# Head-tail and first-head rescheduling in a fused GAT and SAGE kernel: last-head sums in two pieces, scratch placement, earlier start of the aggregation, mask split in head 0

A Trainium2 kernel in raw Bass, reviewed for correctness before it was run.

## The reference

~~~python
import numpy as np
import jax
import jax.numpy as jnp
def _softmax(x, axis=-1):
    return jax.nn.softmax(x, axis=axis)
def _gelu(x):
    return jax.nn.gelu(x, approximate=True)
def _silu(x):
    return jax.nn.silu(x)
def _sigmoid(x):
    return jax.nn.sigmoid(x)
def _layernorm(x, axis=-1, eps=1e-5):
    m = jnp.mean(x, axis=axis, keepdims=True)
    v = jnp.var(x, axis=axis, keepdims=True)
    return (x - m) / jnp.sqrt(v + eps)
def _scatter_add(tgt, idx, src, axis=0):
    return tgt.at[idx].add(src)
def _segment_sum(src, seg, n):
    return jax.ops.segment_sum(src, seg, n)
kernel_name = 'mk_adj_resnorm_d2_adj_512_10e2f9'
def setup_inputs(seed: int = 0):
    np.random.seed(seed)
    _w = jnp.asarray
    def _rec_inputs():
        import jax
        import jax.numpy as jnp
        _gk = jax.random.key(seed)
        x = -0.0005207 + 1.001 * jax.random.normal(jax.random.fold_in(_gk, 1), (16, 1024, 512), jnp.float32)
        _w = (1.0 + jnp.arange(1024, dtype=jnp.float32)) ** -0.5
        _w = _w / _w.mean()
        _pij = jnp.clip(0.015625 * _w[:, None] * _w[None, :], 0.0, 1.0)
        _a = jax.random.uniform(jax.random.fold_in(_gk, 2), (16, 1024, 1024)) < _pij
        _a = jnp.logical_or(_a, jnp.eye(1024, dtype=bool))
        _af = _a.astype(jnp.float32)
        adj = _af
        return x, adj
    x, adj = _rec_inputs()
    def _L0_gnn_setup():
        import jax, jax.numpy as jnp
        import numpy as np
        N = 4096
        F_IN = 512
        UNITS = 64
        HEADS = 8
        NEG_BIG = -10000000000.0
        key = jax.random.key(seed)
        ks = jax.random.split(key, 7)
        X = jax.random.normal(ks[0], (1, N, F_IN), dtype=jnp.float32)
        A = (jax.random.uniform(ks[1], (1, N, N)) < 0.008).astype(jnp.float32)
        A = jnp.maximum(A, jnp.eye(N, dtype=jnp.float32)[None])
        glorot = lambda k, shp: jax.random.uniform(k, shp, jnp.float32, -1.0, 1.0) * jnp.sqrt(6.0 / (shp[-2] + shp[-1]))
        W = glorot(ks[2], (HEADS, F_IN, UNITS))
        b = jnp.zeros((HEADS, UNITS), dtype=jnp.float32)
        a_self = glorot(ks[3], (HEADS, UNITS, 1))[..., 0]
        a_neigh = glorot(ks[4], (HEADS, UNITS, 1))[..., 0]
        return {'X': X, 'A': A, 'W': W, 'b': b, 'a_self': a_self, 'a_neigh': a_neigh}
    _L0_gnn_all = _L0_gnn_setup()
    _L0_gnn_in = {k: v for k, v in _L0_gnn_all.items() if k in ('W', 'b', 'a_self', 'a_neigh', )}
    del _L0_gnn_all
    def _L1_gnn_setup():
        import jax, jax.numpy as jnp
        import numpy as np
        EPS = 1e-06
        key = jax.random.key(seed)
        k1, k2, k3 = jax.random.split(key, 3)
        B, N, F, O = (8, 4096, 512, 512)
        x = jax.random.normal(k1, (B, N, F), dtype=jnp.float32)
        adj = jax.random.uniform(k2, (B, N, N), dtype=jnp.float32)
        W = jax.random.normal(k3, (O, 2 * F), dtype=jnp.float32) * (1.0 / np.sqrt(2 * F))
        return {'x': x, 'adj': adj, 'W': W}
    _L1_gnn_all = _L1_gnn_setup()
    _L1_gnn_in = {k: v for k, v in _L1_gnn_all.items() if k in ('W', )}
    del _L1_gnn_all
    return {
        "x": x,
        "adj": adj,
        "L0_gnn_W": _L0_gnn_in["W"],
        "L0_gnn_b": _L0_gnn_in["b"],
        "L0_gnn_a_self": _L0_gnn_in["a_self"],
        "L0_gnn_a_neigh": _L0_gnn_in["a_neigh"],
        "L1_gnn_W": _L1_gnn_in["W"],
    }
def reference(x, adj, L0_gnn_W, L0_gnn_b, L0_gnn_a_self, L0_gnn_a_neigh, L1_gnn_W):
    import jax
    import jax.numpy as jnp
    def _L0_gnn_ref(X, A, W, b, a_self, a_neigh):
        import jax, jax.numpy as jnp
        import numpy as np
        N = 4096
        F_IN = 512
        UNITS = 64
        HEADS = 8
        NEG_BIG = -10000000000.0
        feats = jnp.einsum('bnf,hfu->bhnu', X, W)
        e_self = jnp.einsum('bhnu,hu->bhn', feats, a_self)
        e_neigh = jnp.einsum('bhnu,hu->bhn', feats, a_neigh)
        dense = e_self[..., :, None] + e_neigh[..., None, :]
        dense = jax.nn.leaky_relu(dense, negative_slope=0.2)
        dense = dense + NEG_BIG * (1.0 - A[:, None, :, :])
        att = jax.nn.softmax(dense, axis=-1)
        out = jnp.einsum('bhij,bhju->bhiu', att, feats) + b[None, :, None, :]
        out = out.transpose(0, 2, 1, 3).reshape(X.shape[0], X.shape[1], HEADS * UNITS)
        return jax.nn.relu(out)
    def _L1_gnn_ref(x, adj, W):
        import jax, jax.numpy as jnp
        import numpy as np
        EPS = 1e-06
        deg = jnp.sum(adj, axis=-1, keepdims=True)
        agg = jnp.einsum('bij,bjf->bif', adj, x) / jnp.maximum(deg, EPS)
        cat = jnp.concatenate([x, agg], axis=2)
        out = jnp.einsum('bnf,of->bno', cat, W)
        return jax.nn.relu(out)
    x = _layernorm(x + _L0_gnn_ref(x, adj, L0_gnn_W, L0_gnn_b, L0_gnn_a_self, L0_gnn_a_neigh), axis=-1)
    x = _layernorm(x + _L1_gnn_ref(x, adj, L1_gnn_W), axis=-1)
    return x
_drawn_inputs = setup_inputs
def setup_inputs(seed=0):
    import zlib
    import numpy as np
    out = dict(_drawn_inputs(seed))
    spreads = {'L0_gnn_b': (0.0, 0.1)}
    factors = {}
    for name, (base, spread) in spreads.items():
        noise = np.random.default_rng([zlib.crc32(name.encode()), seed]).standard_normal(out[name].shape)
        drawn = base * np.exp(spread * noise) if base else spread * noise
        out[name] = jnp.asarray(drawn.astype(out[name].dtype))
    for name, factor in factors.items():
        out[name] = (out[name] * factor).astype(out[name].dtype)
    return out
~~~

## The kernel before

This version passed the check below.

Parts that the change does not touch are left out, as marked.

~~~python
from contextlib import ExitStack
import concourse.bass as bass
from concourse import mybir
F32 = mybir.dt.float32
F32R = mybir.dt.float32r
BF16 = mybir.dt.bfloat16
F16 = mybir.dt.float16
ALU = mybir.AluOpType
ACT = mybir.ActivationFunctionType
AX = mybir.AxisListType
P = 128
LN_EPS = 1e-5
DEG_EPS = 1e-6
SLOPE = 0.2
STEP = 2.0 ** 100
X1_SCALE = 2.0 ** 11
MASK_SLOTS = 6
STEP_SLOTS = 3
PARTS = 3
class Signal:
    def __init__(self, sem, per_batch):
        self.sem, self.per_batch = sem, per_batch
# ... lines 23 to 25 left out
def gat_sage_kernel(nc, x, adj, gat_w, gat_b, gat_self, gat_neigh, sage_w, out):
    B, N, D = x.shape
    H, _, U = gat_w.shape
    T = N // P
    KC = D // P
    HALF = T // 2
    U1 = U + 1
    HU = H * U
    SC = 2 * H
    BANK = 512
    TPB = BANK // P
    QPB = 3
    GROUPS = (T + QPB - 1) // QPB
    lower_by, made = {}, [0, 0]
    for h in range(H):
        for jt in range(T):
            by_pool = jt in (1, 4) or (jt == 6 and h < H - 1)
            made[by_pool] += 1
            lower_by[h, jt] = by_pool, made[by_pool]
    NDVE, NPOOL = made
    AGG_BANKS = ((0, 1, 2, 6), (7, 3, 0, 1))
    O1_BANKS = (4, 6)
    FIRST, SECOND = slice(0, HALF), slice(HALF, T)
    CHAIN = 5 + 4 * T
    with ExitStack() as ctx:
        def sb(name, shape, dt):
            return ctx.enter_context(nc.sbuf_tensor(name, shape, dt))
        def sem(name):
            return ctx.enter_context(nc.semaphore(name))
# ... lines 55 to 62 left out
        wah_wide = sb("wah_wide", [P, (KC - 1) * SC + P], F32R)
        wal_wide = sb("wal_wide", [P, (KC - 1) * SC + P], F32R)
        wah, wal = (w[:, 0:KC * SC].rearrange("p (c n) -> p c n", c=KC) for w in (wah_wide, wal_wide))
        w1h = sb("w1h", [P, 2 * KC, D], F32R)
        w1l = sb("w1l", [P, 2 * KC, D], F32R)
        xs = sb("xs", [P, T, D], F32)
        x1_parts = sb("x1_parts", [P, 2, T, D], F16)
        x1h, x1l = x1_parts[:, 0], x1_parts[:, 1]
        pool32 = x1_parts[:, :, :, :].rearrange("p k t d -> p (k t d)").bitcast(F32)
        def head_buffer(k):
            return pool32[:, k * 2 * T * U1:(k + 1) * 2 * T * U1].rearrange("p (k t u) -> p k t u", k=2, t=T)
        val32 = head_buffer(0)
        weighted = head_buffer(1).rearrange("p k t u -> p (k t u)").rearrange("p (t k u) -> p t k u", k=2, u=U1)
        feat = sb("feat", [P, T, H, U1], F32)
        trh = sb("trh", [P, KC, HALF * P], F32R)
        trl = sb("trl", [P, KC, HALF * P], F32R)
        adj_nat = sb("adj_nat", [P, 2, N], F32)
        adj_bf = sb("adj_bf", [P, 2, N], BF16)
        adj_t = sb("adj_t", [P, T, N], BF16)
        sc_row = sb("sc_row", [SC, N], F32)
        sc_hl = sb("sc_hl", [48, N], F32R)
        s_bc = sb("s_bc", [P, N], F32)
# ... lines 85 to 87 left out
        mask = sb("mask", [P, 2, MASK_SLOTS, N], BF16)
        val = sb("val", [P, 2, PARTS, 2, T, U1], BF16)
        sc_nat = sb("sc_nat", [P, T, SC], F32)
        nmax16 = sb("nmax16", [SC, 1], F32)
# ... lines 92 to 99 left out
        qry_w = sb("qry_w", [P, 2, T, H], F32)
        rden = sb("rden", [P, T, H], F32)
        z = s_bc[:, :].rearrange("p (s d) -> p s d", s=2)
        stats = sb("stats", [P, 2, 6], F32)
# ... lines 104 to 123 left out
        bank = [ctx.enter_context(nc.psum_tensor(f"bank{k}", [P, BANK], F32)) for k in range(6)]
        pair = ctx.enter_context(nc.psum_tensor("pair", [P, 2 * BANK], F32))
# ... lines 126 to 161 left out
        val_f32 = signal("val_f32", 2 * H)
        val_p0 = signal("val_p0", H + 1)
        val_rest0 = signal("val_rest0", 2)
        val_rest = signal("val_rest", H - 1)
        val_p1 = signal("val_p1", H + 1)
        val_p2 = signal("val_p2", H + 1)
        sums_ps = signal("sums_ps", H * GROUPS)
        weighted_ok = signal("weighted_ok", H * GROUPS)
        head_ok = signal("head_ok", H - 1)
        last_head_ok = signal("last_head_ok", 1)
        deg_ps = signal("deg_ps", 1)
        deg_max = signal("deg_max", 1)
        rdeg_ok = signal("rdeg_ok", 1)
        rden_ok = signal("rden_ok", 1)
        ln0_norm = signal("ln0_norm", T)
        ln0_sum = signal("ln0_sum", T)
        ln0_mv = signal("ln0_mv", T)
        ln0_sd = signal("ln0_sd", T)
        ln0_nb = signal("ln0_nb", T)
        x1_ok = signal("x1_ok", T)
        x1_hi = signal("x1_hi", T)
        x1_lo = signal("x1_lo", T)
        agg_ps = signal("agg_ps", 2 * KC)
        aggt_hi = signal("aggt_hi", 2 * KC)
# ... lines 186 to 197 left out
        def rows(v):
            return v.rearrange("h u -> (h u)").partition_broadcast(P)
        def col(c):
            return slice(c * P, (c + 1) * P)
        N_CONST = 10
        turnstile = sem("turnstile")
# ... lines 204 to 207 left out
        def _(sp):
            for c in range(KC):
                sp.dma_start(w_raw[:, c, :].rearrange("p (h u) -> p h u", h=H),
                             gat_w[:, col(c), :].rearrange("h p u -> p h u")).then_inc(w_in[0], 16)
            sp.dma_start(a_bc[:, 0, :], rows(gat_self)).then_inc(w_in[1], 16)
            sp.dma_start(a_bc[:, 1, :], rows(gat_neigh)).then_inc(w_in[1], 16)
# ... lines 214 to 217 left out
            def load_x(b, t):
                sp.dma_start(xs[:, t, :], x[b, t * P:(t + 1) * P, :]).then_inc(x_in[t].sem, 16)
            def load_adj(b, t):
                sp.dma_start(adj_nat[:, t % 2, :], adj[b, t * P:(t + 1) * P, :]).then_inc(a_in[t % 2], 16)
# ... lines 222 to 248 left out
        def _(pool):
# ... lines 250 to 254 left out
            for base in (0, -32):
                pool.affine_select(out=pick32, in_=pick32, compare_op=ALU.not_equal, fill=1.0,
                                   base=base, pattern=[[-1, H]],
                                   channel_multiplier=1).then_inc(pool_const, 1)
                pool.wait_ge(pool_const, 3 if base == 0 else 4)
            pool.tensor_copy(pick[:], pick32).then_inc(consts, 1)
            pool.wait_ge(consts, 1)
# ... lines 262 to 269 left out
            def value_rest(b, h):
                val_f32.wait(pool, b, 2 * h + 2)
                val_p0.wait(pool, b, h + 2)
                pool.tensor_tensor(val32, val32, val[:, h % 2, 0], ALU.subtract).then_inc(val_rest.sem, 1)
            def add_branches(b, h):
                weighted_ok.wait(pool, b, (h + 1) * GROUPS)
                pool.tensor_tensor(feat[:, :, h, :], weighted[:, :, 0, :], weighted[:, :, 1, :],
                                   ALU.add).then_inc(head_ok.sem, 1)
            with pool.Fori(0, B) as b:
                for h in range(H):
                    for jt in range(T):
                        by_pool, _ = lower_by[h, jt]
                        if not by_pool:
                            continue
                        g = h * T + jt
                        mask1.wait(pool, b, g + 1)
                        pool.tensor_tensor(mask[:, 1, g % MASK_SLOTS], adj_t[:, jt, :],
                                           mask[:, 0, g % MASK_SLOTS],
                                           ALU.subtract).then_inc(mask2_pool.sem, 1)
                        if jt == 1 and h + 1 < H:
                            value_rest(b, h + 1)
                        if jt == 4 and h >= 1:
                            add_branches(b, h - 1)
                def norm(t):
                    if t >= 2:
                        ln0_sum.wait(pool, b, t - 1)
                    pool.tensor_tensor(z[:, t % 2].rearrange("p (h u) -> p h u", h=H), feat[:, t, :, 0:U],
                                       rden[:, t, :].unsqueeze(2).broadcast_to([P, H, U]),
                                       ALU.mult).then_inc(ln0_norm.sem, 1)
                def x1_low(t):
                    x1_hi.wait(pool, b, t + 1)
                    pool.tensor_tensor(x1l[:, t, :], xs[:, t, :], x1h[:, t, :], ALU.subtract).then_inc(x1_lo.sem, 1)
                rden_ok.wait(pool, b, 1)
                last_head_ok.wait(pool, b, 1)
                ln0_norm.wait(pool, b, 1)
                norm(1)
                norm(2)
                for t in range(T):
                    x1_low(t)
                    if t + 3 < T:
                        norm(t + 3)
        @block.scalar
        def _(act):
            def copy(o, i, s, scale=1.0):
                act.activation(o, i, ACT.Copy, scale=scale).then_inc(s, 1)
            for c in range(2 * KC):
                act.wait_ge(w1_ps, c + 1)
                copy(w1h[:, c, :], bank[c % 2][:], w1_hi)
            def value_p0(b, h, tiles=slice(0, T)):
                val_f32.wait(act, b, 2 * h + (1 if tiles.stop == HALF else 2))
                if h >= 2:
                    sums_ps.wait(act, b, (h - 1) * GROUPS)
                copy(val[:, h % 2, 0, :, tiles], val32[:, :, tiles], val_p0.sem)
            def value_p1(b, h, tiles=slice(0, T)):
                if h == 0:
                    val_rest0.wait(act, b, 1 if tiles.stop == HALF else 2)
                else:
                    val_rest.wait(act, b, h)
                copy(val[:, h % 2, 1, :, tiles], val32[:, :, tiles], val_p1.sem)
            with act.Fori(0, B) as b:
                def x_high(t):
                    xt_ps.wait(act, b, t + 1)
                    if t == HALF:
                        sc_ps.wait(act, b, 1)
                    if t >= HALF:
                        ft_ps.wait(act, b, t - HALF + 1)
                    copy(trh[:, :, col(t % HALF)], bank[t % 2][:].rearrange("p (k n) -> p k n", k=KC), xt_hi.sem)
                def cast_adj(t):
                    act.wait_ge(a_in[t % 2], b * (16 * T // 2) + 16 * (t // 2) + 16)
# ... lines 339 to 346 left out
                def self_scores(h):
# ... lines 348 to 351 left out
                    sb_sb.wait(act, b, h + 1)
                def make_step(g):
                    h, jt = divmod(g, T)
                    if g >= STEP_SLOTS:
                        mask1.wait(act, b, g - STEP_SLOTS + 1)
                    act.activation(step[:, g % STEP_SLOTS], s_bc[:], ACT.Relu, scale=STEP,
                                   bias=n_step[:, jt, h:h + 1]).then_inc(stepped.sem, 1)
                def weight_exp(o, a, k):
                    weights_in.wait(act, b, 4)
                    act.activation(o, a[:], ACT.Exp, scale=k).then_inc(weights.sem, 1)
                cast_adj(0)
                cast_adj(1)
# ... lines 364 to 379 left out
                weight_exp(key_w[:, 0], dn, 1.0)
                weight_exp(key_w[:, 1], dn, SLOPE)
                value_p0(b, 0, FIRST)
                weight_exp(qry_w[:, 0], ts_lo, 1.0 - SLOPE)
                weight_exp(qry_w[:, 1], ts_hi, SLOPE - 1.0)
                self_scores(0)
                value_p1(b, 0, FIRST)
                make_step(0)
                make_step(1)
                value_p0(b, 0, SECOND)
                make_step(2)
                value_p1(b, 0, SECOND)
                for h in range(H):
                    if h >= 1:
                        self_scores(h)
                    for jt in range(T):
                        g = h * T + jt
                        if g >= 3:
                            make_step(g)
                        if jt == 3 and h + 1 < H:
                            value_p0(b, h + 1)
                        if jt == 5 and h + 1 < H:
                            value_p1(b, h + 1)
                def x1_high(t):
                    ln0_nb.wait(act, b, t + 1)
                    act.activation(xs[:, t, :], xs[:, t, :], ACT.Identity, bias=nb[:, t:t + 1],
                                   scale=rs[:, t:t + 1]).then_inc(x1_ok.sem, 1)
                    x1_ok.wait(act, b, t + 1)
                    copy(x1h[:, t, :], xs[:, t, :], x1_hi.sem)
                def x1t_high(t):
                    x1t_ps.wait(act, b, t + 1)
                    if t >= 1:
                        o1_ps.wait(act, b, t)
                    copy(x1t_h[:], bank[5][:].rearrange("p (k n) -> p k n", k=KC), x1t_hi.sem)
                for t in range(T):
                    ln0_mv.wait(act, b, t + 1)
                    act.activation(sd[:, t:t + 1], mv[:, t, 1:2], ACT.Sqrt, bias=eps[:, 0:1],
                                   scale=1.0 / X1_SCALE ** 2).then_inc(ln0_sd.sem, 1)
                    x1_high(t)
                    if t == 3:
                        x1t_high(0)
                def agg_high(half):
                    for f in range(KC):
                        agg_ps.wait(act, b, half * KC + f + 1)
                        copy(trh[:, f, :], bank[AGG_BANKS[half][f]][:], aggt_hi.sem)
                def by_degree(t):
                    if t == 0:
                        rdeg_ok.wait(act, b, 1)
                    o2_ps.wait(act, b, t + 1)
                    if t >= 2:
                        o_sum.wait(act, b, t - 1)
                    copy(o2s[:, t % 2], bank[2][:], o2_sb.sem, rdeg[:, t:t + 1])
                def ln1_root(t):
                    ln1_mv.wait(act, b, t + 1)
                    act.activation(sd1[:, t % 2:t % 2 + 1], mv1[:, t % 2, 1:2], ACT.Sqrt,
                                   bias=eps[:, 1:2]).then_inc(ln1_sd.sem, 1)
                agg_high(0)
                x1t_high(1)
                for t in range(T):
                    by_degree(t)
                    if t == HALF - 1:
                        agg_high(1)
                    if t + 2 < T:
# ... lines 443 to 447 left out
        def _(dve):
# ... lines 449 to 455 left out
            for c in range(KC):
                for k in range(2):
                    dve.tensor_tensor(prod[:, 0], w_raw[:, c, :], a_bc[:, k, :], ALU.mult).then_inc(wa_step, 1)
                    dve.wait_ge(wa_step, n + 1)
                    dve.tensor_reduce(wa32[:, c, k * H:(k + 1) * H], prod[:, 0].rearrange("p (h u) -> p h u", h=H),
                                      AX.X, ALU.add).then_inc(wa_step, 1)
                    dve.wait_ge(wa_step, n + 2)
                    n += 2
# ... lines 464 to 467 left out
            for c in range(2 * KC):
                dve.wait_ge(w1_hi, c + 1)
                dve.tensor_tensor(w1l[:, c, :], bank[c % 2][:], w1h[:, c, :].bitcast(F32),
                                  ALU.subtract).then_inc(w1_lo, 1)
            def value_f32(b, h, tiles):
                if h >= 1:
                    val_p2.wait(dve, b, h + 1)
                dve.tensor_tensor(val32[:, :, tiles], feat[:, tiles, h, :].unsqueeze(1).broadcast_to([P, 2, HALF, U1]),
                                  key_w[:, :, tiles, h:h + 1].to_broadcast([P, 2, HALF, U1]),
                                  ALU.mult).then_inc(val_f32.sem, 1)
            def value_rest0(b, tiles):
                count = 1 if tiles.stop == HALF else 2
                val_p0.wait(dve, b, count)
                val_f32.wait(dve, b, count)
                dve.tensor_tensor(val32[:, :, tiles], val32[:, :, tiles], val[:, 0, 0, :, tiles],
                                  ALU.subtract).then_inc(val_rest0.sem, 1)
            def value_p2(b, h, tiles=slice(0, T)):
                if h == 0:
                    val_rest0.wait(dve, b, 1 if tiles.stop == HALF else 2)
                val_p1.wait(dve, b, 1 if tiles.stop == HALF else h + 2)
                dve.tensor_tensor(val[:, h % 2, 2, :, tiles], val32[:, :, tiles], val[:, h % 2, 1, :, tiles],
                                  ALU.subtract).then_inc(val_p2.sem, 1)
            def weigh_sums(b, h):
                if h >= 1:
                    head_ok.wait(dve, b, h)
                for k in range(GROUPS):
                    q0, q1 = k * QPB, min(T, (k + 1) * QPB)
                    sums_ps.wait(dve, b, h * GROUPS + k + 1)
                    dve.tensor_tensor(
                        weighted[:, q0:q1], bank[3 * (h % 2) + k][:, 0:(q1 - q0) * 2 * U1].rearrange(
                            "p (q k u) -> p q k u", k=2, u=U1),
                        qry_w[:, :, q0:q1, h:h + 1].rearrange("p k q o -> p q k o").to_broadcast(
                            [P, q1 - q0, 2, U1]), ALU.mult).then_inc(weighted_ok.sem, 1)
            dve.wait_ge(w_in[2], 16)
            with dve.Fori(0, B) as b:
                steps = [0]
                def link(ins):
                    ins.then_inc(chain.sem, 1)
                    steps[0] += 1
                def linked():
                    chain.wait(dve, b, steps[0])
                link(dve.memset(feat[:, :, :, U:U1], 1.0))
                def x_low(t):
                    xt_hi.wait(dve, b, t + 1)
                    c = t % HALF
                    dve.tensor_tensor(trl[:, :, col(c)], bank[t % 2][:].rearrange("p (k n) -> p k n", k=KC),
                                      trh[:, :, col(c)].bitcast(F32), ALU.subtract).then_inc(xt_lo.sem, 1)
                def adj_rows(t):
                    at_ps.wait(dve, b, t + 1)
                    dve.tensor_copy(adj_t[:, :, col(t)],
                                    bank[2 + t % 2][:].bitcast(BF16).rearrange("p (k n) -> p k n", k=T)).then_inc(
                        at_sb.sem, 1)
                def score_low(i):
                    half = slice(i * HALF * P, (i + 1) * HALF * P)
                    sc_hi.wait(dve, b, i + 1)
                    dve.tensor_tensor(sc_hl[32:32 + SC, half], bank[6][0:SC, :],
                                      sc_hl[0:SC, half].bitcast(F32), ALU.subtract).then_inc(sc_lo.sem, 1)
                def feature_rows(t):
                    ft_ps.wait(dve, b, t + 1)
                    dve.tensor_tensor(feat[:, t, :, 0:U], bank[4 + t % 2][:].rearrange("p (h u) -> p h u", h=H),
                                      bias_bc[:].rearrange("p (h u) -> p h u", h=H), ALU.add).then_inc(ft_sb.sem, 1)
                adj_rows(0)
                x_low(0)
# ... lines 531 to 573 left out
                at_sb.wait(dve, b, T)
                ft_sb.wait(dve, b, HALF)
                weights.wait(dve, b, 2)
                value_f32(b, 0, FIRST)
                feature_rows(6)
                value_rest0(b, FIRST)
                def mask_upper(g):
                    h, jt = divmod(g, T)
                    stepped.wait(dve, b, g + 1)
                    if g >= MASK_SLOTS:
                        h0, j0 = divmod(g - MASK_SLOTS, T)
                        if j0 == T - 1:
                            sums_ps.wait(dve, b, (h0 + 1) * GROUPS)
                        else:
                            mask_used.wait(dve, b, h0 * (T - 1) + j0 + 1)
                    dve.tensor_tensor(mask[:, 0, g % MASK_SLOTS], step[:, g % STEP_SLOTS], adj_t[:, jt, :],
                                      ALU.min).then_inc(mask1.sem, 1)
                def mask_lower(g):
                    h, jt = divmod(g, T)
                    if not lower_by[h, jt][0]:
                        mask1.wait(dve, b, g + 1)
                        dve.tensor_tensor(mask[:, 1, g % MASK_SLOTS], adj_t[:, jt, :], mask[:, 0, g % MASK_SLOTS],
                                          ALU.subtract).then_inc(mask2_dve.sem, 1)
                mask_upper(0)
                value_p2(b, 0, FIRST)
                mask_lower(0)
                feature_rows(7)
                mask_upper(1)
                ft_sb.wait(dve, b, T)
                value_f32(b, 0, SECOND)
                mask_upper(2)
                value_rest0(b, SECOND)
                mask_lower(2)
                value_p2(b, 0, SECOND)
                for g in range(3, H * T):
                    h, jt = divmod(g, T)
                    mask_upper(g)
                    if g >= 4:
                        mask_lower(g - 1)
                    if jt == (0 if h else 3) and h + 1 < H:
                        value_f32(b, h + 1, FIRST)
                        value_f32(b, h + 1, SECOND)
                    if jt == 2 and h >= 1:
                        weigh_sums(b, h - 1)
                    if jt == 6 and h + 1 < H:
                        value_p2(b, h + 1)
                mask_lower(H * T - 1)
                head_ok.wait(dve, b, H - 1)
                link(dve.reciprocal(rden[:, :, 0:H - 1].unsqueeze(3), feat[:, :, 0:H - 1, U:U1]))
                weigh_sums(b, H - 1)
                weighted_ok.wait(dve, b, H * GROUPS)
                dve.tensor_tensor(feat[:, :, H - 1, :], weighted[:, :, 0, :], weighted[:, :, 1, :],
                                  ALU.add).then_inc(last_head_ok.sem, 1)
                last_head_ok.wait(dve, b, 1)
                dve.reciprocal(rden[:, :, H - 1:H].unsqueeze(3), feat[:, :, H - 1:H, U:U1]).then_inc(rden_ok.sem, 1)
                linked()
                rden_ok.wait(dve, b, 1)
                dve.tensor_tensor(z[:, 0].rearrange("p (h u) -> p h u", h=H), feat[:, 0, :, 0:U],
                                  rden[:, 0, :].unsqueeze(2).broadcast_to([P, H, U]),
                                  ALU.mult).then_inc(ln0_norm.sem, 1)
                def ln0_stats(t):
                    ln0_norm.wait(dve, b, t + 1)
                    dve.scalar_tensor_tensor(out=xs[:, t, :], in0=z[:, t % 2], scalar=0.0, in1=xs[:, t, :],
                                             op0=ALU.max, op1=ALU.add).then_inc(ln0_sum.sem, 1)
                    ln0_sum.wait(dve, b, t + 1)
                    link(dve.bn_stats(stats[:, t % 2], xs[:, t, :]))
                    linked()
                    stand(dve)
                    dve.bn_aggr(mv[:, t, :], stats[:, t % 2]).then_inc(ln0_mv.sem, 1)
                def ln0_factors(t):
                    ln0_sd.wait(dve, b, t + 1)
                    link(dve.reciprocal(rs[:, t:t + 1], sd[:, t:t + 1]))
                    linked()
                    dve.scalar_tensor_tensor(out=nb[:, t:t + 1], in0=mv[:, t, 0:1], scalar=-1.0, in1=rs[:, t:t + 1],
                                             op0=ALU.mult, op1=ALU.mult).then_inc(ln0_nb.sem, 1)
                def x1t_low(t):
                    x1t_hi.wait(dve, b, t + 1)
                    dve.tensor_tensor(x1t_l[:], bank[5][:].rearrange("p (k n) -> p k n", k=KC),
                                      x1t_h[:].bitcast(F32), ALU.subtract).then_inc(x1t_lo.sem, 1)
                for t in range(T):
                    ln0_stats(t)
                    ln0_factors(t)
                    if t == 0:
                        deg_ps.wait(dve, b, 1)
                        dve.tensor_scalar(degc[:], bank[7][:, 0:T], DEG_EPS, None, ALU.max).then_inc(deg_max.sem, 1)
                        deg_max.wait(dve, b, 1)
                        dve.reciprocal(rdeg[:], degc[:]).then_inc(rdeg_ok.sem, 1)
                    if t == 4:
                        x1t_low(0)
                def ln1(t):
                    s = t % 2
                    if t >= 2:
                        y_ok.wait(dve, b, t - 1)
                    o2_sb.wait(dve, b, t + 1)
                    dve.tensor_tensor(z[:, s], bank[O1_BANKS[s]][:], o2s[:, s], ALU.add).then_inc(o_sum.sem, 1)
                    o_sum.wait(dve, b, t + 1)
                    dve.scalar_tensor_tensor(out=z[:, s], in0=z[:, s], scalar=0.0, in1=xs[:, t, :],
                                             op0=ALU.max, op1=ALU.add).then_inc(res_ok.sem, 1)
                    res_ok.wait(dve, b, t + 1)
                    link(dve.bn_stats(stats[:, s], z[:, s]))
# ... lines 674 to 676 left out
                def ln1_end(t):
                    s = t % 2
                    ln1_sd.wait(dve, b, t + 1)
                    link(dve.reciprocal(rs1[:, s:s + 1], sd1[:, s:s + 1]))
                    linked()
                    dve.wait_ge(y_stored[s], b * (16 * T // 2) + 16 * (t // 2) + 16)
                    dve.tensor_scalar(y_out[:, s], z[:, s], mv1[:, s, 0:1], rs1[:, s:s + 1],
                                      ALU.subtract, ALU.mult).then_inc(y_ok.sem, 1)
                def agg_low(half):
                    for f in range(KC):
                        aggt_hi.wait(dve, b, half * KC + f + 1)
                        dve.tensor_tensor(trl[:, f, :], bank[AGG_BANKS[half][f]][:], trh[:, f, :].bitcast(F32),
                                          ALU.subtract).then_inc(aggt_lo.sem, 1)
# ... lines 690 to 702 left out
        def _(pe):
            def mm(o, l, r, start, stop):
                return pe.matmul(o, l, r, start=start, stop=stop, skip_group_check=True)
            pe.wait_ge(consts, 1)
            pe.wait_ge(w_in[3], 16)
            for f in range(2 * KC):
                if f >= 2:
                    pe.wait_ge(w1_lo, f - 1)
                for c in range(KC):
                    ins = pe.transpose(bank[f % 2][:, col(c)], sage_raw[:, c, f * P:(f + 1) * P], ident[:])
                ins.then_inc(w1_ps, 1)
            pe.wait_ge(w1_lo, 2 * KC)
            pe.wait_ge(w_ready, 4)
# ... lines 716 to 722 left out
            with pe.Fori(0, B) as b:
# ... lines 724 to 731 left out
                def scores(i):
                    xt_lo.wait(pe, b, (i + 1) * HALF)
                    if i == 1:
                        sc_f32.wait(pe, b, 1)
# ... lines 736 to 740 left out
                def turn_x(t):
# ... lines 742 to 744 left out
                    for k in range(KC):
                        ins = pe.transpose(bank[t % 2][:, col(k)], xs[:, t, col(k)], ident[:])
                    ins.then_inc(xt_ps.sem, 1)
                def turn_adj(t):
                    adj_cast.wait(pe, b, t + 1)
                    if t >= 2:
                        at_sb.wait(pe, b, t - 1)
                    for jt in range(T):
                        ins = pe.transpose(bank[2 + t % 2][:].bitcast(BF16)[:, col(jt)], adj_bf[:, t % 2, col(jt)],
                                           ident_bf[:])
                    ins.then_inc(at_ps.sem, 1)
                turn_adj(0)
                turn_x(0)
# ... lines 758 to 778 left out
                for t in range(T):
                    ins = pe.transpose(bank[7][:, t * SC:(t + 1) * SC], sc_row[:, col(t)], ident[0:SC, 0:SC])
                ins.then_inc(nat_ps.sem, 1)
                turn_adj(5)
                turn_adj(6)
                diag_ok.wait(pe, b, 1)
                sc_lo.wait(pe, b, 2)
                mm(bank[6][:, 0:SC], ones16[:], diag16[:], True, True).then_inc(max_ps.sem, 1)
                turn_adj(7)
                features(6)
                def broadcast(h):
# ... lines 790 to 794 left out
                    for i in range(2):
                        ins = mm(bank[6 + i], pick[:, h:h + 1].to_broadcast([48, P]),
                                 sc_hl[:, i * BANK:(i + 1) * BANK], True, True)
                    ins.then_inc(sb_ps.sem, 1)
                broadcast(0)
                features(7)
                for h in range(H):
                    val_p2.wait(pe, b, h + 2 if h else 1)
                    if h >= 2:
                        weighted_ok.wait(pe, b, (h - 1) * GROUPS)
                    for jt in range(T):
                        g = h * T + jt
                        if h == 0 and jt == HALF:
                            val_p2.wait(pe, b, 2)
                        by_pool, count = lower_by[h, jt]
                        (mask2_pool if by_pool else mask2_dve).wait(pe, b, count)
                        mask1.wait(pe, b, g + 1)
                        for q in range(T):
                            k, i = divmod(q, QPB)
                            for kind in range(2):
                                at = (2 * i + kind) * U1
                                for part in range(PARTS):
                                    ins = mm(bank[3 * (h % 2) + k][:, at:at + U1],
                                             mask[:, kind, g % MASK_SLOTS, col(q)],
                                             val[:, h % 2, part, kind, jt, :],
                                             jt == 0 and i == 0 and kind == 0 and part == 0,
                                             jt == T - 1)
                            if jt == T - 1 and (i == QPB - 1 or q == T - 1):
                                ins.then_inc(sums_ps.sem, 1)
                        if jt < T - 1:
                            ins.then_inc(mask_used.sem, 1)
                        if jt == 1 and h + 1 < H:
                            broadcast(h + 1)
                    if h == H - 1:
                        sb_sb.wait(pe, b, H)
                        for q in range(T):
                            for jt in range(T):
                                ins = mm(bank[7][:, q:q + 1], adj_t[:, jt, col(q)], ones_bf[:], jt == 0, jt == T - 1)
                        ins.then_inc(deg_ps.sem, 1)
                def aggregate(half, f, jt):
                    for i, r in enumerate((x1h, x1l)):
                        ins = mm(bank[AGG_BANKS[half][f]][:], r[:, jt, col(f)],
                                 adj_t[:, jt, half * HALF * P:(half + 1) * HALF * P],
                                 jt == 0 and i == 0, jt == T - 1 and i == 1)
                    if jt == T - 1:
                        ins.then_inc(agg_ps.sem, 1)
                def turn_x1(t):
                    if t >= 1:
                        x1t_lo.wait(pe, b, t)
                    for k in range(KC):
                        ins = pe.transpose(bank[5][:, col(k)], xs[:, t, col(k)], ident[:])
                    ins.then_inc(x1t_ps.sem, 1)
                def own(t):
                    x1t_lo.wait(pe, b, t + 1)
# ... lines 849 to 853 left out
                def neighbours(t):
                    aggt_lo.wait(pe, b, (t // HALF + 1) * KC)
                    if t >= 1:
                        o2_sb.wait(pe, b, t)
                    c = t % HALF
                    split_product(bank[2][:], [trh[:, k, col(c)] for k in range(KC)],
                                  [trl[:, k, col(c)] for k in range(KC)], [w1h[:, KC + k, :] for k in range(KC)],
                                  [w1l[:, KC + k, :] for k in range(KC)]).then_inc(o2_ps.sem, 1)
                for jt in range(T):
                    x1_lo.wait(pe, b, jt + 1)
                    for f in range(KC):
                        aggregate(0, f, jt)
                    if jt == 0:
                        deg_max.wait(pe, b, 1)
                    for f in range(2):
                        aggregate(1, f, jt)
                    if jt == 1:
                        turn_x1(0)
                    if jt == 4:
                        own(0)
                turn_x1(1)
                for t in range(T):
                    if t < 2:
                        aggt_lo.wait(pe, b, t + 1)
                        for jt in range(T):
                            aggregate(1, 2 + t, jt)
                    neighbours(t)
                    if t + 1 < T:
                        own(t + 1)
                    if t + 2 < T:
                        turn_x1(t + 2)
                res_ok.wait(pe, b, T)
_INS = ["x", "adj", "L0_gnn_W", "L0_gnn_b", "L0_gnn_a_self", "L0_gnn_a_neigh", "L1_gnn_W"]
def kernel(**inputs):
    import numpy as _np
# ... lines 889 to 893 left out
    for name in _INS:
        a = _np.ascontiguousarray(inputs[name])
        arrays[f"in_{name}_dram"] = a
        args.append(nc.dram_tensor(f"in_{name}_dram", a.shape, _mybir.dt.from_np(a.dtype), kind="ExternalInput").ap())
    out = nc.dram_tensor("out_0_dram", inputs["x"].shape, _mybir.dt.float32, kind="ExternalOutput").ap()
    gat_sage_kernel(nc, *args, out)
    r = _run(nc, [arrays], core_ids=[0])
    return r.results[0]["out_0_dram"]
~~~

## The change

The change shortens two serial stretches of each batch. At the end of the attention heads, the last head's sums are weighed group by group, so rows 0 to 2 can enter the first layer norm while groups 1 and 2 are still pending. The `weighted` scratch moves to the end of `x1_parts`, so early `x1h` and `x1l` tiles can be written meanwhile. ScalarE makes the fp16 high part directly from the affine, and TensorE starts aggregating it before the low part exists. In head 0, the GpSimd mask tiles and the next head's value preparation move later, so the pipeline fills with masks first.

~~~diff
--- before.py
+++ after.py
@@ -38,9 +38,9 @@
     GROUPS = (T + QPB - 1) // QPB
     lower_by, made = {}, [0, 0]
     for h in range(H):
         for jt in range(T):
-            by_pool = jt in (1, 4) or (jt == 6 and h < H - 1)
+            by_pool = jt in ((2, 4, 6) if h == 0 else (1, 4) if h == H - 1 else (1, 4, 6))
             made[by_pool] += 1
             lower_by[h, jt] = by_pool, made[by_pool]
     NDVE, NPOOL = made
     AGG_BANKS = ((0, 1, 2, 6), (7, 3, 0, 1))
@@ -68,12 +68,11 @@
         xs = sb("xs", [P, T, D], F32)
         x1_parts = sb("x1_parts", [P, 2, T, D], F16)
         x1h, x1l = x1_parts[:, 0], x1_parts[:, 1]
         pool32 = x1_parts[:, :, :, :].rearrange("p k t d -> p (k t d)").bitcast(F32)
-        def head_buffer(k):
-            return pool32[:, k * 2 * T * U1:(k + 1) * 2 * T * U1].rearrange("p (k t u) -> p k t u", k=2, t=T)
-        val32 = head_buffer(0)
-        weighted = head_buffer(1).rearrange("p k t u -> p (k t u)").rearrange("p (t k u) -> p t k u", k=2, u=U1)
+        HEAD = 2 * T * U1
+        val32 = pool32[:, 0:HEAD].rearrange("p (k t u) -> p k t u", k=2, t=T)
+        weighted = pool32[:, T * D - HEAD:T * D].rearrange("p (t k u) -> p t k u", k=2, u=U1)
         feat = sb("feat", [P, T, H, U1], F32)
         trh = sb("trh", [P, KC, HALF * P], F32R)
         trl = sb("trl", [P, KC, HALF * P], F32R)
         adj_nat = sb("adj_nat", [P, 2, N], F32)
@@ -167,13 +166,13 @@
         val_p2 = signal("val_p2", H + 1)
         sums_ps = signal("sums_ps", H * GROUPS)
         weighted_ok = signal("weighted_ok", H * GROUPS)
         head_ok = signal("head_ok", H - 1)
-        last_head_ok = signal("last_head_ok", 1)
+        last_head_ok = signal("last_head_ok", 2)
         deg_ps = signal("deg_ps", 1)
         deg_max = signal("deg_max", 1)
         rdeg_ok = signal("rdeg_ok", 1)
-        rden_ok = signal("rden_ok", 1)
+        rden_ok = signal("rden_ok", 2)
         ln0_norm = signal("ln0_norm", T)
         ln0_sum = signal("ln0_sum", T)
         ln0_mv = signal("ln0_mv", T)
         ln0_sd = signal("ln0_sd", T)
@@ -285,9 +284,9 @@
                         mask1.wait(pool, b, g + 1)
                         pool.tensor_tensor(mask[:, 1, g % MASK_SLOTS], adj_t[:, jt, :],
                                            mask[:, 0, g % MASK_SLOTS],
                                            ALU.subtract).then_inc(mask2_pool.sem, 1)
-                        if jt == 1 and h + 1 < H:
+                        if jt == (1 if h else 4) and h + 1 < H:
                             value_rest(b, h + 1)
                         if jt == 4 and h >= 1:
                             add_branches(b, h - 1)
                 def norm(t):
@@ -296,17 +295,20 @@
                     pool.tensor_tensor(z[:, t % 2].rearrange("p (h u) -> p h u", h=H), feat[:, t, :, 0:U],
                                        rden[:, t, :].unsqueeze(2).broadcast_to([P, H, U]),
                                        ALU.mult).then_inc(ln0_norm.sem, 1)
                 def x1_low(t):
-                    x1_hi.wait(pool, b, t + 1)
+                    x1_ok.wait(pool, b, t + 1)
                     pool.tensor_tensor(x1l[:, t, :], xs[:, t, :], x1h[:, t, :], ALU.subtract).then_inc(x1_lo.sem, 1)
                 rden_ok.wait(pool, b, 1)
                 last_head_ok.wait(pool, b, 1)
                 ln0_norm.wait(pool, b, 1)
                 norm(1)
                 norm(2)
                 for t in range(T):
                     x1_low(t)
+                    if t == 0:
+                        rden_ok.wait(pool, b, 2)
+                        last_head_ok.wait(pool, b, 2)
                     if t + 3 < T:
                         norm(t + 3)
         @block.scalar
         def _(act):
@@ -385,28 +387,30 @@
                 self_scores(0)
                 value_p1(b, 0, FIRST)
                 make_step(0)
                 make_step(1)
+                make_step(2)
                 value_p0(b, 0, SECOND)
-                make_step(2)
+                make_step(3)
                 value_p1(b, 0, SECOND)
                 for h in range(H):
                     if h >= 1:
                         self_scores(h)
                     for jt in range(T):
                         g = h * T + jt
-                        if g >= 3:
+                        if g >= 4:
                             make_step(g)
-                        if jt == 3 and h + 1 < H:
+                        if jt == (3 if h else 5) and h + 1 < H:
                             value_p0(b, h + 1)
-                        if jt == 5 and h + 1 < H:
+                        if jt == (5 if h else 7) and h + 1 < H:
                             value_p1(b, h + 1)
-                def x1_high(t):
+                def x1_parts_of(t):
                     ln0_nb.wait(act, b, t + 1)
+                    act.activation(x1h[:, t, :], xs[:, t, :], ACT.Identity, bias=nb[:, t:t + 1],
+                                   scale=rs[:, t:t + 1]).then_inc(x1_hi.sem, 1)
+                    x1_hi.wait(act, b, t + 1)
                     act.activation(xs[:, t, :], xs[:, t, :], ACT.Identity, bias=nb[:, t:t + 1],
                                    scale=rs[:, t:t + 1]).then_inc(x1_ok.sem, 1)
-                    x1_ok.wait(act, b, t + 1)
-                    copy(x1h[:, t, :], xs[:, t, :], x1_hi.sem)
                 def x1t_high(t):
                     x1t_ps.wait(act, b, t + 1)
                     if t >= 1:
                         o1_ps.wait(act, b, t)
@@ -414,9 +418,9 @@
                 for t in range(T):
                     ln0_mv.wait(act, b, t + 1)
                     act.activation(sd[:, t:t + 1], mv[:, t, 1:2], ACT.Sqrt, bias=eps[:, 0:1],
                                    scale=1.0 / X1_SCALE ** 2).then_inc(ln0_sd.sem, 1)
-                    x1_high(t)
+                    x1_parts_of(t)
                     if t == 3:
                         x1t_high(0)
                 def agg_high(half):
                     for f in range(KC):
@@ -486,12 +490,12 @@
                     val_rest0.wait(dve, b, 1 if tiles.stop == HALF else 2)
                 val_p1.wait(dve, b, 1 if tiles.stop == HALF else h + 2)
                 dve.tensor_tensor(val[:, h % 2, 2, :, tiles], val32[:, :, tiles], val[:, h % 2, 1, :, tiles],
                                   ALU.subtract).then_inc(val_p2.sem, 1)
-            def weigh_sums(b, h):
+            def weigh_sums(b, h, groups=range(GROUPS)):
                 if h >= 1:
                     head_ok.wait(dve, b, h)
-                for k in range(GROUPS):
+                for k in groups:
                     q0, q1 = k * QPB, min(T, (k + 1) * QPB)
                     sums_ps.wait(dve, b, h * GROUPS + k + 1)
                     dve.tensor_tensor(
                         weighted[:, q0:q1], bank[3 * (h % 2) + k][:, 0:(q1 - q0) * 2 * U1].rearrange(
@@ -596,37 +600,45 @@
                                           ALU.subtract).then_inc(mask2_dve.sem, 1)
                 mask_upper(0)
                 value_p2(b, 0, FIRST)
                 mask_lower(0)
+                mask_upper(1)
+                mask_lower(1)
                 feature_rows(7)
-                mask_upper(1)
+                mask_upper(2)
                 ft_sb.wait(dve, b, T)
                 value_f32(b, 0, SECOND)
-                mask_upper(2)
+                mask_upper(3)
                 value_rest0(b, SECOND)
-                mask_lower(2)
+                mask_lower(3)
                 value_p2(b, 0, SECOND)
-                for g in range(3, H * T):
+                def lower_at_once(g):
+                    return g < T or g % T == T - 1
+                for g in range(4, H * T):
                     h, jt = divmod(g, T)
                     mask_upper(g)
-                    if g >= 4:
+                    if not lower_at_once(g - 1):
                         mask_lower(g - 1)
-                    if jt == (0 if h else 3) and h + 1 < H:
+                    if lower_at_once(g):
+                        mask_lower(g)
+                    if jt == (0 if h else 4) and h + 1 < H:
                         value_f32(b, h + 1, FIRST)
                         value_f32(b, h + 1, SECOND)
                     if jt == 2 and h >= 1:
                         weigh_sums(b, h - 1)
-                    if jt == 6 and h + 1 < H:
+                    if jt == (6 if h else 7) and h + 1 < H:
                         value_p2(b, h + 1)
-                mask_lower(H * T - 1)
                 head_ok.wait(dve, b, H - 1)
                 link(dve.reciprocal(rden[:, :, 0:H - 1].unsqueeze(3), feat[:, :, 0:H - 1, U:U1]))
-                weigh_sums(b, H - 1)
-                weighted_ok.wait(dve, b, H * GROUPS)
-                dve.tensor_tensor(feat[:, :, H - 1, :], weighted[:, :, 0, :], weighted[:, :, 1, :],
-                                  ALU.add).then_inc(last_head_ok.sem, 1)
-                last_head_ok.wait(dve, b, 1)
-                dve.reciprocal(rden[:, :, H - 1:H].unsqueeze(3), feat[:, :, H - 1:H, U:U1]).then_inc(rden_ok.sem, 1)
+                def last_head_rows(i, tiles):
+                    weighted_ok.wait(dve, b, (H - 1) * GROUPS + (1 if i == 0 else GROUPS))
+                    dve.tensor_tensor(feat[:, tiles, H - 1, :], weighted[:, tiles, 0, :], weighted[:, tiles, 1, :],
+                                      ALU.add).then_inc(last_head_ok.sem, 1)
+                    last_head_ok.wait(dve, b, i + 1)
+                    dve.reciprocal(rden[:, tiles, H - 1:H].unsqueeze(3),
+                                   feat[:, tiles, H - 1:H, U:U1]).then_inc(rden_ok.sem, 1)
+                weigh_sums(b, H - 1, (0,))
+                last_head_rows(0, slice(0, QPB))
                 linked()
                 rden_ok.wait(dve, b, 1)
                 dve.tensor_tensor(z[:, 0].rearrange("p (h u) -> p h u", h=H), feat[:, 0, :, 0:U],
                                   rden[:, 0, :].unsqueeze(2).broadcast_to([P, H, U]),
@@ -651,14 +663,18 @@
                     dve.tensor_tensor(x1t_l[:], bank[5][:].rearrange("p (k n) -> p k n", k=KC),
                                       x1t_h[:].bitcast(F32), ALU.subtract).then_inc(x1t_lo.sem, 1)
                 for t in range(T):
                     ln0_stats(t)
+                    if t < 2:
+                        weigh_sums(b, H - 1, (1 + t,))
                     ln0_factors(t)
                     if t == 0:
                         deg_ps.wait(dve, b, 1)
                         dve.tensor_scalar(degc[:], bank[7][:, 0:T], DEG_EPS, None, ALU.max).then_inc(deg_max.sem, 1)
                         deg_max.wait(dve, b, 1)
                         dve.reciprocal(rdeg[:], degc[:]).then_inc(rdeg_ok.sem, 1)
+                    if t == 1:
+                        last_head_rows(1, slice(QPB, T))
                     if t == 4:
                         x1t_low(0)
                 def ln1(t):
                     s = t % 2
@@ -830,14 +846,14 @@
                         for q in range(T):
                             for jt in range(T):
                                 ins = mm(bank[7][:, q:q + 1], adj_t[:, jt, col(q)], ones_bf[:], jt == 0, jt == T - 1)
                         ins.then_inc(deg_ps.sem, 1)
-                def aggregate(half, f, jt):
-                    for i, r in enumerate((x1h, x1l)):
-                        ins = mm(bank[AGG_BANKS[half][f]][:], r[:, jt, col(f)],
-                                 adj_t[:, jt, half * HALF * P:(half + 1) * HALF * P],
-                                 jt == 0 and i == 0, jt == T - 1 and i == 1)
-                    if jt == T - 1:
+                def aggregate(half, f, jt, part):
+                    r = (x1h, x1l)[part]
+                    ins = mm(bank[AGG_BANKS[half][f]][:], r[:, jt, col(f)],
+                             adj_t[:, jt, half * HALF * P:(half + 1) * HALF * P],
+                             jt == 0 and part == 0, jt == T - 1 and part == 1)
+                    if jt == T - 1 and part == 1:
                         ins.then_inc(agg_ps.sem, 1)
                 def turn_x1(t):
                     if t >= 1:
                         x1t_lo.wait(pe, b, t)
@@ -859,25 +875,28 @@
                     split_product(bank[2][:], [trh[:, k, col(c)] for k in range(KC)],
                                   [trl[:, k, col(c)] for k in range(KC)], [w1h[:, KC + k, :] for k in range(KC)],
                                   [w1l[:, KC + k, :] for k in range(KC)]).then_inc(o2_ps.sem, 1)
                 for jt in range(T):
-                    x1_lo.wait(pe, b, jt + 1)
-                    for f in range(KC):
-                        aggregate(0, f, jt)
-                    if jt == 0:
-                        deg_max.wait(pe, b, 1)
-                    for f in range(2):
-                        aggregate(1, f, jt)
+                    for part, ready in enumerate((x1_hi, x1_lo)):
+                        ready.wait(pe, b, jt + 1)
+                        for f in range(KC):
+                            aggregate(0, f, jt, part)
+                        if jt == 0 and part == 0:
+                            deg_max.wait(pe, b, 1)
+                        for f in range(2):
+                            aggregate(1, f, jt, part)
                     if jt == 1:
+                        weighted_ok.wait(pe, b, H * GROUPS)
                         turn_x1(0)
                     if jt == 4:
                         own(0)
                 turn_x1(1)
                 for t in range(T):
                     if t < 2:
                         aggt_lo.wait(pe, b, t + 1)
                         for jt in range(T):
-                            aggregate(1, 2 + t, jt)
+                            for part in range(2):
+                                aggregate(1, 2 + t, jt, part)
                     neighbours(t)
                     if t + 1 < T:
                         own(t + 1)
                     if t + 2 < T:
~~~

## The check

The check is the build for the chip, then a run in the instruction-level simulator with its race detector on. The run must end, and the outputs must be finite and agree with the reference within bounds. The ways it can end:

A. it passes
B. a data race: two accesses to the same memory (SBUF, PSUM or DRAM) that nothing orders, a PSUM bank conflict among them
C. a semaphore race: a wait that different increments can meet, or an increment or clear that is not ordered with a wait and can change what the wait sees
D. deadlock or hang: instructions wait on each other for ever, whether the build finds the cycle, the simulator stops, or the run times out
E. NaN or inf turns up in an output or on the way
F. wrong values: finite, but they differ from the reference by more than the check allows
G. a read of memory that was never written or still holds another tile's data, or an access out of bounds
H. the build refuses the kernel: no space, an operand or instruction that the hardware rules do not allow, or a check of the builder such as low-precision accumulation
I. the chip stops the program with an error

## The review, before the run

**Scratch overlay (most risk).** `pool32` has 4096 words. `val32` holds 0..1040 and `weighted` now holds 3056..4096. `x1h` is words 0..2048, and `x1l[t]` starts at 2048+256t. So `weighted` overlaps the end of `x1l[3]` (2816..3072) and all of `x1l[4..7]`.
- Pool writes `x1l[0]` before the second half of the last head, but that is 2048..2304, which is clear.
- `x1_low(1)` and later follow `rden_ok.wait(pool, b, 2)` and `last_head_ok.wait(pool, b, 2)`. Both come after DVE's last read of `weighted`.
- `x1h` overlaps only `val32`. Its last reader is `value_p2(b, 7)`, ordered through `val_p2`, `sums_ps`, DVE and `ln0_nb`.
- In the next batch, DVE has passed `aggt_hi` 8, so TensorE's reads of `x1h` and `x1l` are over.

**Banks of the last head.** Head 7 uses banks 3, 4 and 5.
- Bank 3 is an aggregation bank. DVE reads group 0 and waits `weighted_ok` 22 before anything leads to `x1_hi` 1.
- Bank 4 (`own(0)`, jt 4) and bank 5 (`turn_x1(0)`, jt 1) are now read late. Both sit behind the new `weighted_ok.wait(pe, b, H * GROUPS)`, which is 24.
- Bank 7 (degree) stays behind `deg_max`, still ahead of the first `aggregate(1, ...)`.
- Banks 0..2 belong to head 6 and were read at h=7, jt=2.
- The first matmul of each aggregation bank is still jt 0, part 0. By the Trainium skill's PSUM page that flag clears the bank's written bits, and no other group is live there.

**Counts per batch.**
- `last_head_ok` and `rden_ok`: 2 increments, `per_batch` 2.
- `weighted_ok`: 21+1+1+1 = 24.
- `agg_ps`: 4+2+2 = 8, only at part 1.
- `x1_hi` and `x1_ok`: 8 each.
- `chain`: the number of links is unchanged.
- Pool masks: 3+18+2 = 23, the same total as before.

**DVE lower masks.** In head 0, 0, 1 and 3 are explicit, 2, 4 and 6 are Pool's, and 5 and 7 run at once. Later heads do jt 0..6 one step late and jt 7 at once, Pool's tiles aside. Tile 62 is done at g=63, then 63 itself. Each tile is made once, in the order that `lower_by` counts.

**Head 0 for a cycle.**
- ACT issues steps 0, 1 and 2 before `value_p0` SECOND. DVE needs `stepped` 3 before `value_f32` SECOND, so that holds. Step 3 follows and meets `mask_upper(3)`.
- For head 1, `value_f32` is at DVE jt 4, `value_p0` at ACT jt 5 and `value_rest` on Pool after tile 4. `value_p1` is at ACT jt 7 and `value_p2` at DVE jt 7.
- `mask_upper(6)` and `mask_upper(7)` need `mask_used` 1 and 2, from tiles 0 and 1. Both are now DVE tiles made early. Pool's tile 6 follows `value_rest`, and nothing before it needs tile 6.
- Step slots are guarded by `mask1` and mask slots by `mask_used` or `sums_ps`.

**Tail for a cycle.** DVE t=1 posts `rden_ok` 2 after `ln0_factors(1)`, which needs only ACT's second root. Pool then does `norm(3)`, and `ln0_norm` 4 is first wanted at DVE t=3. `norm(1)` and `norm(2)` use rows 1 and 2, covered by `slice(0, QPB)`. ACT's `x1t_high(0)` at t=3 needs TensorE at jt 1, hence `x1_lo` 2, which Pool can reach.

**ScalarE high part.** `x1h` is written from unnormalised `xs`, then `x1_hi.wait(act, ...)` orders the in-place overwrite. `x1_low` waits for `x1_ok`, which follows both. `turn_x1` reads `xs` after `x1_lo`, hence after `x1_ok`. Both activations use the same affine, and the skill's ScalarE page gives fp32 internal compute. `x1l` is taken from the fp32 row and keeps the residual.

**Same-engine hazards.** The second reciprocal has no direct DVE wait, but Pool's `norm(3)` returns through `ln0_norm` 4. `z` aliases `s_bc`; `stepped` 64 is passed first.

**Shapes.** 1040 = 8·2·65, so the new rearrange fits. The sliced reciprocals keep four dimensions.

Least trust: the late reads of banks 4 and 5 together with `weighted` on top of `x1l[3..7]`. Each has an explicit wait.

Chances: A 88%, B 5%, C 1%, D 3%, E 0.5%, F 1%, G 0.5%, H 0.5%, I 0.5%.
Forecast: A.

## The result

The version passed the check.

## An earlier try

An earlier version of this change failed with a data race:

~~~text
RaceCondition: Single-core race (core 0)
WRITE(x1_parts) without proper synchronization with prior op WRITE(x1_parts) which is Pool instruction #60, but this WRITE is only synchronized with Pool instructions through #58.
Prior Instruction I-511 :  PL TensorTensor wait:S[x1_ok]>=R[Pool_tmp_504] out=[dt.float16@x1_parts_set+4096:[[8192, 128], [1, 512]]] in=[dt.float32@xs_set:[[4096, 128], [1, 512]], dt.float16@x1_parts_set:[[8192, 128], [1, 512]]] op=AluOpType.subtract  update:S[x1_lo]++1
Current Instruction I-2091 : DVE TensorTensor wait:S[sums_ps]>=R[DVE_tmp_2088] out=[dt.float32@x1_parts_set+1820:[[4096, 128], [1, 260]]] in=[dt.float32@bank5_set:[[512, 128], [1, 260]], dt.float32@qry_w_set+55:[[128, 128], [8, 2], [64, 2], [0, 65]]] op=AluOpType.mult  update:S[weighted_ok]++1
~~~

From that version to this one:

~~~diff
--- before.py
+++ after.py
@@ -63,22 +63,21 @@
         wah_wide = sb("wah_wide", [P, (KC - 1) * SC + P], F32R)
         wal_wide = sb("wal_wide", [P, (KC - 1) * SC + P], F32R)
         wah, wal = (w[:, 0:KC * SC].rearrange("p (c n) -> p c n", c=KC) for w in (wah_wide, wal_wide))
         w1h = sb("w1h", [P, 2 * KC, D], F32R)
         w1l = sb("w1l", [P, 2 * KC, D], F32R)
         xs = sb("xs", [P, T, D], F32)
         x1_parts = sb("x1_parts", [P, 2, T, D], F16)
         x1h, x1l = x1_parts[:, 0], x1_parts[:, 1]
         pool32 = x1_parts[:, :, :, :].rearrange("p k t d -> p (k t d)").bitcast(F32)
-        def head_buffer(k):
-            return pool32[:, k * 2 * T * U1:(k + 1) * 2 * T * U1].rearrange("p (k t u) -> p k t u", k=2, t=T)
-        val32 = head_buffer(0)
-        weighted = head_buffer(1).rearrange("p k t u -> p (k t u)").rearrange("p (t k u) -> p t k u", k=2, u=U1)
+        HEAD = 2 * T * U1
+        val32 = pool32[:, 0:HEAD].rearrange("p (k t u) -> p k t u", k=2, t=T)
+        weighted = pool32[:, T * D - HEAD:T * D].rearrange("p (t k u) -> p t k u", k=2, u=U1)
         feat = sb("feat", [P, T, H, U1], F32)
         trh = sb("trh", [P, KC, HALF * P], F32R)
         trl = sb("trl", [P, KC, HALF * P], F32R)
         adj_nat = sb("adj_nat", [P, 2, N], F32)
         adj_bf = sb("adj_bf", [P, 2, N], BF16)
         adj_t = sb("adj_t", [P, T, N], BF16)
         sc_row = sb("sc_row", [SC, N], F32)
         sc_hl = sb("sc_hl", [48, N], F32R)
         s_bc = sb("s_bc", [P, N], F32)
~~~

## Which parts matter

Each of these was run through the same check:

- the change without its part at lines 618 to 661 (from `if jt == 6 and h + 1 < H:`) of the kernel before: failed with a data race ("RaceCondition: Single-core race (core 0) / WRITE(mask) without proper synchronization with prior op WRITE(mask) which is DVE instruction #217, but this WRITE is only synchronized with DVE instructions through #215. / Prior Instruction I-2035 : DVE TensorTensor wait:S[mask1]>=R[DVE_tmp_2025] out=[dt.bfloat16@mask_set+9216:[[12288, 128], [1, 1024]]] in=[dt.bfloat16@adj_t_set+7168:[[8192, 128], [1, 1024]], dt.bfloat16@mask_set+3072:[[12288, 128], [1, 1024]]] op=AluOpType.subtract  update:S[mask2_dve]++1")
- the change without its part at lines 834 to 879 (from `def aggregate(half, f, jt):`) of the kernel before: passed the check

## Why

**Scratch overlay.** `pool32` has 4096 words. `x1h` takes 0..2048 and `x1l[:, t]` takes 256 words from 2048+256t. `weighted = pool32[:, T * D - HEAD:T * D]` puts the scratch at 3056..4096, so it meets only the tail of `x1l` tile 3 and tiles 4 to 7.

Exactly one `x1_low` call, t = 0, comes before `rden_ok.wait(pool, b, 2)` and `last_head_ok.wait(pool, b, 2)`. It writes 2048..2304, clear of the scratch. The other calls follow both waits, and DVE's reads of `weighted` have ended by then.

The earlier try decides this point. It had the same schedule, with the scratch at 1040..2080. The message fits:
- Pool's write at `x1_parts_set+4096` is in fp16 elements, so it covers words 2048..2304, which is `x1_low(0)`.
- DVE's write at `x1_parts_set+1820`, 260 words long and read from `bank5_set`, is group 2: 1040 + 6·130 = 1820. `qry_w_set+55` is 6·8+7, hence head 7.
- They share words 2048..2080. Nothing ordered them, since `x1_low(0)` no longer waits for the whole last head.

The only edit from that try to this version was the placement.

**Lower masks made once.** `lower_at_once` now makes tile 63 inside the loop, and the trailing `mask_lower(H * T - 1)` is gone. The run without lines 618 to 661 brings that call back. It failed on `mask_set+9216`, which is kind 1, slot 3, with `adj_t_set+7168`, which is jt 7. Tiles 15, 39 and 63 fit those offsets, but only 63 would be written twice, so the duplicate explains the race. The current instruction is not printed.

That run also returned `rden_ok` to one increment while Pool still waits for 2. What this would have done is hidden behind the first failure.

**Banks 3, 4 and 5.** Head 7's sums lie there.
- Bank 3 is read as group 0. `last_head_rows(0, ...)` waits for count 22 of `weighted_ok` before the chain that ends in `x1_hi` 1 begins. Bank 3's first aggregation follows `x1_hi` 1.
- Banks 4 and 5 are read later, at t = 0 and t = 1. TensorE writes bank 5 in `turn_x1(0)` and bank 4 in `own(0)`, both after `weighted_ok.wait(pe, b, H * GROUPS)`.
- The same order already comes through `x1_lo` 2: `x1_low(1)` waits for `last_head_ok` 2, which follows `weighted_ok` 24. The run without lines 834 to 879 lacks the explicit wait and passed, so the order through `x1_lo` was enough there. This version with only that wait removed: not run.

**High part before low part.** TensorE's part 0 waits for `x1_hi`. In ScalarE, `x1_hi.wait(act, b, t + 1)` orders the read of `xs` before the in-place overwrite. `x1_low` waits for `x1_ok`, which comes after both, so the residual uses the normalised row and the finished `x1h`. Keeping the old `x1_hi` wait there would have let Pool start before the overwrite of `xs` (not run).

**Counts.** `rden_ok` and `last_head_ok` rise by 2 and their `per_batch` is 2. `agg_ps` rises only at part 1, 8 in all. Pool makes 3+18+2 = 23 lower masks, as before.

**Not settled.** The runs do not separate the head 0 reordering from the rest, and they show neither speed nor numerical margin. The run without lines 834 to 879 shows that the early start of the aggregation is not needed for correctness.

## On a chip

No chip run is shown. The Trainium skill's page "PSUM — Partial Sum Buffer" says that the chip does not arbitrate when two engines meet in one bank and quadrant, so the hand-over of banks 3, 4 and 5 rests on the waits in the code. Whether the new schedule is faster, and how the fp16 high part written straight from the affine rounds on silicon, is left open by everything shown.

## The review in hindsight

The forecast was right. The step that decided it was the overlay arithmetic: "Pool writes `x1l[0]` before the second half of the last head, but that is 2048..2304, which is clear", set against `weighted` at 3056..4096. The earlier try raced on that same Pool write, with the scratch ending at 2080. The place of least trust named `weighted` on top of `x1l`, the pair that raced there.

The mask count was also sound: "Tile 62 is done at g=63, then 63 itself. Each tile is made once" is what the run without lines 618 to 661 breaks.

One small flaw is real. For banks 4 and 5 the review gave only the new `weighted_ok.wait(pe, b, H * GROUPS)` as the guard. It did not notice that `x1_lo` 2, waited for at jt 1 just before, already carries the same order through `last_head_ok`. The run without lines 834 to 879 passed without the explicit wait. The verdict does not change, but a reader might take that line for the only thing protecting bank 5.

## What to carry to other kernels

When work is split so that a consumer may start after the first piece, list every buffer that shares bytes with the producer's scratch and compare the ranges in one unit. Here a shared strip of 32 words was enough for a race, and moving the scratch removed it. When an item moves into a loop, check that its old call after the loop is gone, because a repeated write to one mask slot, with both calls on DVE, best explains the race reported here. Before naming a wait as the guard, see whether an earlier wait already implies it.
